# A change to a kernel

A Trainium2 kernel in Tile for eight cores. Each change is traced through the code before it is run; then its result is given, and at the end why.

## The inputs

From the reference program:

~~~python
kernel_name = 'mk_xattn_ffn_d1_seqx_r8_9993b8'
~~~

The reference program's inputs, by name, type and shape, before any split over the cores:

~~~text
x: bfloat16 [8, 256, 128]
ctx_512: bfloat16 [8, 256, 64]
L0_xattn_Wk: bfloat16 [128, 128]
L0_xattn_bk: bfloat16 [128]
L0_xattn_Wq: bfloat16 [128, 128]
L0_xattn_bq: bfloat16 [128]
L0_xattn_Wv: bfloat16 [128, 128]
L0_xattn_bv: bfloat16 [128]
L0_xattn_Wck: bfloat16 [64, 128]
L0_xattn_bck: bfloat16 [128]
L0_xattn_Wcq: bfloat16 [128, 128]
L0_xattn_bcq: bfloat16 [128]
L0_xattn_Wcv: bfloat16 [64, 128]
L0_xattn_bcv: bfloat16 [128]
L0_xattn_Wp: bfloat16 [128, 128]
L0_xattn_bp: bfloat16 [128]
L0_ffn_w12: bfloat16 [8, 256, 128]
L0_ffn_w3: bfloat16 [8, 128, 128]
L0_ffn_shared_w1: bfloat16 [512, 128]
L0_ffn_shared_w2: bfloat16 [512, 128]
L0_ffn_shared_w3: bfloat16 [128, 512]
L0_ffn_router_w: bfloat16 [8, 128]
L0_ffn_expert_bias: bfloat16 [8]
~~~

## The kernel

This version passes the check below.

~~~python
from concourse import mybir
F32 = mybir.dt.float32
BF16 = mybir.dt.bfloat16
I32 = mybir.dt.int32
AF = mybir.ActivationFunctionType
OP = mybir.AluOpType
ET = mybir.EngineType
SC = 1.0 / (8.0 ** 0.5)
def input_shard_spec():
    s = ("core_a", "core_b", "hbm")
    return {"x": (s, None, None), "ctx_512": (s, None, None)}
def kernel(tc, ins, outs):
    nc = tc.nc
    with (
        tc.sbuf_pool(name="cst", bufs=1) as cst,
        tc.sbuf_pool(name="wrk", bufs=2) as wrk,
        tc.sbuf_pool(name="pbuf", bufs=4) as pbuf,
        tc.psum_pool(name="psb", bufs=1) as psb,
        tc.psum_pool(name="psf", bufs=2) as psf,
        tc.psum_pool(name="psy", bufs=1) as psy,
        tc.manual_schedule(engines={ET.PE, ET.Activation, ET.DVE, ET.Pool, ET.SP}),
    ):
        V, G, S, T = nc.vector, nc.gpsimd, nc.scalar, nc.tensor
        def const(name, shape, dt=BF16):
            return cst.tile(shape, dt, name=name)
        def load(eng, name, src, shape):
            t = const(name, shape)
            eng.dma_start(out=t[:], in_=src)
            return t
        pad = const("pad", [128, 7, 128])
        V.memset(pad[:, 0:4], 0.0)
        def row(j, n, w=128):
            G.dma_start(out=pad[0:1, j, 0:w], in_=ins[n][:].unsqueeze(0))
            return pad[:, j]
        def mm(out, lhsT, rhs, start=True, stop=True, **kw):
            T.matmul(out, lhsT=lhsT, rhs=rhs, start=start, stop=stop, **kw)
        S.preload_act_table_set("exp_and_others")
        xt = load(nc.sync, "xt", ins["x"][0].rearrange("(a p) c -> p a c", p=128), [128, 2, 128])
        ctx = const("ctx", [128, 2, 128])
        wckv = const("wckv", [128, 2, 128])
        V.memset(ctx[:, :, 64:128], 0.0)
        V.memset(wckv[64:128], 0.0)
        wck, wcv = wckv[:, 0], wckv[:, 1]
        S.dma_start(out=ctx[:, :, 0:64], in_=ins["ctx_512"][0].rearrange("(j a) c -> j a c", a=2))
        wcq = load(nc.sync, "wcq", ins["L0_xattn_Wcq"][:, :], [128, 128])
        S.dma_start(out=wckv[0:64, 0], in_=ins["L0_xattn_Wck"][:, :])
        wk = load(nc.sync, "wk", ins["L0_xattn_Wk"][:, :], [128, 128])
        S.dma_start(out=wckv[0:64, 1], in_=ins["L0_xattn_Wcv"][:, :])
        wq = load(nc.sync, "wq", ins["L0_xattn_Wq"][:, :], [128, 128])
        wv = load(nc.sync, "wv", ins["L0_xattn_Wv"][:, :], [128, 128])
        wp = load(nc.sync, "wp", ins["L0_xattn_Wp"][:, :], [128, 128])
        ones = const("ones", [128, 128])
        G.memset(ones[:], 1.0)
        ident = const("ident", [128, 128])
        G.affine_select(
            out=ident[:], in_=ones[:], pattern=[[-1, 128]], compare_op=OP.is_equal, fill=0.0, base=0, channel_multiplier=1
        )
        slot = const("slot", [128, 4], I32)
        G.iota(slot[:], pattern=[[0, 4]], base=0, channel_multiplier=1)
        mcol = const("mcol", [128, 4], I32)
        G.iota(mcol[:], pattern=[[1, 4]], base=0, channel_multiplier=0)
        bcq = row(0, "L0_xattn_bcq")
        bcv = row(1, "L0_xattn_bcv")
        bq = row(2, "L0_xattn_bq")
        bv = row(3, "L0_xattn_bv")
        tri = const("tri", [128, 128])
        G.affine_select(
            out=tri[:], in_=ones[:], pattern=[[1, 128]], compare_op=OP.is_ge, fill=0.0, base=0, channel_multiplier=-1
        )
        qcx = [[const(f"qcx{t}{j}", [128, 2, 128]) for j in range(2)] for t in range(2)]
        qx = [const(f"qx{t}", [128, 4, 128]) for t in range(2)]
        mhalf = const("mhalf", [128, 1], F32)
        vx = [const(f"vx{t}", [128, 16, 9]) for t in range(2)]
        vc = const("vc", [128, 2, 16, 9])
        mask4 = const("mask4", [128, 4], F32)
        V.memset(mhalf[:], -0.5)
        V.memset(vc[:, :, :, 8:9], 1.0)
        for j in range(2):
            V.memset(qcx[0][j][:], 0.0)
        V.tensor_scalar(slot[:], slot[:], 3, 3, OP.logical_shift_right, OP.bitwise_and)
        V.tensor_tensor(mask4[:], slot[:], mcol[:], OP.is_equal)
        for t in range(2):
            V.memset(vx[t][:, :, 8:9], 1.0)
            V.memset(qx[t][:], 0.0)
        for j in range(2):
            V.memset(qcx[1][j][:], 0.0)
        V.memset(pad[:, 4:7], 0.0)
        big = [psb.tile([128, 2, 4, 128], F32, name=f"big{j}") for j in range(2)]
        wtile = big[0][:, 0].rearrange("p i q -> p (i q)")
        def warm(n, w=4):
            for _ in range(n):
                mm(wtile[:, 0 : 128 * w], ones[:], ones[:].unsqueeze(1).broadcast_to([128, w, 128]))
        warm(5)
        xn = [const(f"xn{a}", [128, 128]) for a in range(2)]
        mv1 = [const(f"mv1{a}", [128, 2], F32) for a in range(2)]
        rs1 = [const(f"rs1{a}", [128, 1], F32) for a in range(2)]
        def stats(src, mv, rs):
            st = wrk.tile([128, 6], F32, name="st")
            V.bn_stats(st[:], src)
            V.bn_aggr(mv[:], st[:])
            V.tensor_scalar(rs[:], mv[:, 1:2], 1e-5, None, OP.add)
            G.tensor_tensor(rs[:], rs[:], mhalf[:], OP.pow)
        def center(dst, src, mv, rs, eng=V):
            eng.tensor_scalar(dst, src, mv[:, 0:1], rs[:], OP.subtract, OP.mult)
        for a in range(2):
            stats(xt[:, a], mv1[a], rs1[a])
        center(xn[1][:], xt[:, 1], mv1[1], rs1[1], G)
        pcT = psf.tile([128, 2, 128], BF16, name="pcT", tag="f")
        for a in range(2):
            T.transpose(pcT[:, a], ctx[:, a], ident[:])
        warm(2, 2)
        ctxT = const("ctxT", [128, 2, 128])
        S.copy(ctxT[:], pcT[:])
        pkc = psf.tile([128, 256], F32, name="pkc", tag="f")
        mm(pkc[:], wck, ctxT[:].rearrange("c a j -> c (a j)"))
        kct = const("kct", [128, 256])
        S.copy(kct[:], pkc[:])
        warm(2, 2)
        kce = [const(f"kce{m}", [128, 256]) for m in range(4)]
        xnT = [const(f"xnT{a}", [128, 128]) for a in range(2)]
        def xpose(a):
            pT = psf.tile([128, 128], BF16, name="pT", tag="f")
            T.transpose(pT[:], xn[a][:], ident[:])
            V.tensor_copy(xnT[a][:], pT[:])
        def proj(dst, b, w, a):
            mm(dst, b, ones[:], stop=False)
            mm(dst, w, xnT[a][:], start=False)
        def values(dst, b, w, lhs):
            mm(dst, ones[:], b, stop=False)
            mm(dst, lhs, w, start=False)
        def mask(eng, dst, src, m):
            eng.tensor_scalar(dst[:], src, mask4[:, m : m + 1], None, OP.mult)
        center(xn[0][:], xt[:, 0], mv1[0], rs1[0])
        xpose(0)
        warm(2, 2)
        pqc0 = [psf.tile([128, 128], F32, name=f"pqc0{j}", tag="f") for j in range(2)]
        for j in range(2):
            mm(pqc0[j][:], bcq, ones[:], stop=False)
        for j in range(2):
            mm(pqc0[j][:], wcq[:], xnT[0][:], start=False)
        for i in range(2):
            S.copy(qcx[0][0][32 * i : 32 * i + 32, i], pqc0[0][32 * i : 32 * i + 32, :])
        mask(V, kce[0], kct[:], 0)
        for i in range(2, 4):
            V.tensor_copy(qcx[0][1][32 * i : 32 * i + 32, i - 2], pqc0[1][32 * i : 32 * i + 32, :])
        mask(V, kce[1], kct[:], 1)
        bank = [psy.tile([128, 512], F32, name=f"bank{t}") for t in range(2)]
        pvc = bank[0][:, 0:256].rearrange("k (a c) -> k a c", a=2)
        for a in range(2):
            values(pvc[:, a], bcv, wcv, ctxT[:, a])
        ke = [[const(f"ke{t}{m}", [128, 128]) for m in range(4)] for t in range(2)]
        kt = [const(f"kt{t}", [128, 128]) for t in range(2)]
        qt1 = const("qt1", [128, 128])
        qct1 = const("qct1", [128, 128])
        acc = [b[:, 0:288].rearrange("q (k i m d) -> q k i m d", k=2, i=4, m=4) for b in bank]
        yn = [const(f"yn{t}", [128, 2, 4, 4, 8]) for t in range(2)]
        def norm(t, kinds=slice(0, 2), ms=slice(0, 4)):
            src = acc[t][:, kinds, :, ms]
            rec = wrk.tile([128, 2, 4, 4], F32, name="rec", bufs=4)[:, kinds, :, ms]
            V.reciprocal(rec, src[:, :, :, :, 8])
            V.tensor_tensor(
                yn[t][:, kinds, :, ms], src[:, :, :, :, 0:8], rec.unsqueeze(4).broadcast_to([*rec.shape, 8]), OP.mult
            )
        class Unit:
            def __init__(self, t, kind, m):
                self.t, self.kind, self.m = t, kind, m
            def scores(self):
                t, m = self.t, self.m
                self.ps = big[units.index(self) % 2]
                for b in range(2):
                    if self.kind == 1:
                        l = kce[m][:, 128 * b : 128 * b + 128]
                        for j in range(2):
                            mm(self.ps[:, b, 2 * j : 2 * j + 2], l, qcx[t][j][:])
                    else:
                        mm(self.ps[:, b], ke[0][m + b][:] if t == 0 else ke[b][m][:], qx[t][:])
            def exp(self):
                self.p = pbuf.tile([128, 2, 4, 128], BF16, name="p", tag="p")
                S.activation(self.p[:], self.ps[:], AF.Exp, scale=SC)
            def causal(self):
                if self.kind == 0:
                    b0 = self.t
                    pf = self.p[:, b0:].rearrange("k b i q -> k (b i) q")
                    V.tensor_tensor(pf, pf, tri[:].unsqueeze(1).broadcast_to([128, 4 * (2 - b0), 128]), OP.mult)
            def pv(self):
                a, k, m, t = acc[self.t], self.kind, self.m, self.t
                for i in range(4):
                    for b in range(2):
                        if k == 0 and t == 0:
                            mm(a[:, 0, i, m + b], self.p[:, b, i], vx[0][:, 4 * i + m + b])
                        else:
                            v = vc[:, b, 4 * i + m] if k else vx[b][:, 4 * i + m]
                            mm(a[:, k, i, m], self.p[:, b, i], v, start=(b == 0), stop=(b == 1))
        units = [Unit(*k) for k in [(0, 1, 0), (0, 1, 1), (0, 1, 2), (0, 0, 0), (0, 0, 2), (0, 1, 3)]]
        units += [Unit(1, 0, m) for m in range(4)] + [Unit(1, 1, m) for m in range(4)]
        rwT = const("rwT", [128, 8])
        x1 = [b[:, 0:128] for b in bank]
        mv2 = [const(f"mv2{t}", [128, 2], F32) for t in range(2)]
        rs2 = [const(f"rs2{t}", [128, 1], F32) for t in range(2)]
        xfT = [const(f"xfT{t}", [128, 128]) for t in range(2)]
        sg = [const(f"sg{t}", [128, 8], F32) for t in range(2)]
        gate = [const(f"gate{t}", [128, 8]) for t in range(2)]
        gb = [[const(f"gb{t}{j}", [128, 4, 128]) for j in range(2)] for t in range(2)]
        mine = [const(f"mine{t}", [128, 128]) for t in range(2)]
        def proj_y(t):
            pyT = psf.tile([128, 128], F32, name="pyT", tag="f")
            for k in range(2):
                mm(pyT[:], yn[t][:, k].rearrange("q i m d -> q (i m d)"), ident[:], start=(k == 0), stop=(k == 1))
            yT = wrk.tile([128, 128], BF16, name="yT")
            V.tensor_copy(yT[:], pyT[:])
            mm(x1[t], ident[:], xt[:, t], stop=False, skip_group_check=True)
            mm(x1[t], ones[:], bp, start=False, stop=False, skip_group_check=True)
            return yT
        def res(t, yT):
            mm(x1[t], yT[:], wp[:], start=False, stop=False, skip_group_check=True)
        def ln2(t):
            xf = wrk.tile([128, 128], BF16, name="xf")
            center(xf[:], x1[t], mv2[t], rs2[t])
            return xf
        def xpose2(t, xf):
            pfT = psf.tile([128, 128], BF16, name="pfT", tag="f")
            T.transpose(pfT[:], xf[:], ident[:])
            V.tensor_copy(xfT[t][:], pfT[:])
        def router(t):
            pr = psf.tile([128, 2, 8], F32, name="pr", tag="f")
            mm(pr[:, 0], xfT[t][:], rwT[:])
            mm(pr[:, 1], ones[:], eb1[:, 0:8])
            return pr
        def top2(t, pr):
            s = sg[t]
            V.tensor_scalar(s[:], s[:], 0.5, 0.5, OP.mult, OP.add)
            sb = wrk.tile([128, 8], F32, name="sb")
            top = wrk.tile([128, 8], F32, name="top")
            V.tensor_tensor(sb[:], s[:], pr[:, 1], OP.add)
            V.max(top[:], sb[:])
            V.scalar_tensor_tensor(gate[t][:], sb[:], top[:, 1:2], s[:], OP.is_ge, OP.mult)
        def gates(t, j, eng):
            pg = psf.tile([128, 4, 128], F32, name="pg", tag="f")
            for e in range(4):
                mm(pg[:, e], gate[t][:, 4 * j + e : 4 * j + e + 1].broadcast_to([128, 128]), ident[:])
            eng(gb[t][j][:], pg[:])
        bk = [big[j][:, k] for j in range(2) for k in range(2)]
        def up(t, g, w, k):
            for j in range(4):
                mm(bk[k][:, j], s12T[:, w, j] if g == 0 else w12T[:, 4 * g - 4 + j, w], xfT[t][:])
        def silu(k):
            u = wrk.tile([128, 4, 128], BF16, name="u", bufs=4)
            S.activation(u[:], bk[k], AF.Silu)
            return u
        def evac(k):
            h = wrk.tile([128, 4, 128], BF16, name="h2", bufs=2)
            S.copy(h[:], bk[k])
            return h[:]
        def prod(u, h2):
            hh = wrk.tile([128, 4, 128], BF16, name="hh", bufs=6)
            V.tensor_tensor(hh[:], u[:], h2, OP.mult)
            return hh
        def gated(eng, t, g, hh):
            eng.tensor_tensor(hh[:], hh[:], gb[t][g - 1][:], OP.mult)
        def down(t, g, hh):
            for j in range(4):
                mm(
                    x1[t], hh[:, j], s3T[:, j] if g == 0 else w3T[:, 4 * g - 4 + j],
                    start=False, stop=False, skip_group_check=True,
                )
        units[0].scores()
        units[1].scores()
        bp = eb1 = rw = s12T = None
        for u, un in enumerate(units):
            if u == 12:
                S.activation(sg[0][:], pr[:, 0], AF.Tanh, scale=0.5)
            un.exp()
            if u == 0:
                mm(bank[1][:, 0:128], wk[:], xnT[0][:])
                proj(bank[1][:, 128:256], bq, wq[:], 0)
                V.tensor_copy(vc[:, :, :, 0:8], pvc.rearrange("k a (h d) -> k a h d", d=8))
                mask(V, kce[2], kct[:], 2)
                V.tensor_copy(kt[0][:], bank[1][:, 0:128])
                for m in range(2, 4):
                    mask(G, ke[0][m], kt[0][:], m)
                for i in range(4):
                    V.tensor_copy(qx[0][32 * i : 32 * i + 32, i], bank[1][32 * i : 32 * i + 32, 128:256])
                for m in range(2):
                    mask(V, ke[0][m], kt[0][:], m)
                xpose(1)
                s12T = const("s12T", [128, 2, 4, 128])
                for i, n in enumerate(("L0_ffn_shared_w1", "L0_ffn_shared_w2")):
                    nc.sync.dma_start_transpose(out=s12T[:, i].rearrange("p b h -> p (b h)"), in_=ins[n][:, :])
                w12T = const("w12T", [128, 8, 2, 128])
                nc.sync.dma_start_transpose(
                    out=w12T[:].rearrange("p e a h -> p (e a h)"), in_=ins["L0_ffn_w12"][:, :, :].rearrange("e h d -> (e h) d")
                )
                s3T = const("s3T", [128, 4, 128])
                nc.sync.dma_start_transpose(out=s3T[:], in_=ins["L0_ffn_shared_w3"][:, :])
                w3T = const("w3T", [128, 8, 128])
                nc.sync.dma_start_transpose(
                    out=w3T[:].rearrange("p e d -> p (e d)"), in_=ins["L0_ffn_w3"][:, :, :].rearrange("e d h -> (e d) h")
                )
            if u >= 1 and u != 7:
                units[u - 1].pv()
            if u == 6:
                norm(0)
            if u == 8:
                stats(x1[0], mv2[0], rs2[0])
            if u == 7:
                yT = proj_y(0)
            if u == 10:
                xpose2(0, xf)
            if u == 12:
                top2(0, pr)
                norm(1, slice(0, 1))
                norm(1, slice(1, 2), slice(0, 2))
            if u == 13:
                gates(0, 0, V.tensor_copy)
                gates(0, 1, V.tensor_copy)
            un.causal()
            if u + 2 < len(units):
                units[u + 2].scores()
            if u == 0:
                pv0 = psf.tile([128, 128], F32, name="pv0", tag="f")
                values(pv0[:], bv, wv[:], xnT[0][:])
                V.tensor_copy(vx[0][:, :, 0:8], pv0[:].rearrange("k (h d) -> k h d", d=8))
                mask(V, kce[3], kct[:], 3)
            if u == 1:
                mm(bank[1][:, 256:384], wk[:], xnT[1][:])
                proj(bank[1][:, 384:512], bq, wq[:], 1)
                V.tensor_copy(qt1[:], bank[1][:, 384:512])
                V.tensor_copy(kt[1][:], bank[1][:, 256:384])
                for i in range(4):
                    G.tensor_copy(qx[1][32 * i : 32 * i + 32, i], qt1[32 * i : 32 * i + 32, :])
                for m in range(2, 4):
                    mask(G, ke[1][m], kt[1][:], m)
                for m in range(2):
                    mask(V, ke[1][m], kt[1][:], m)
                bp = row(4, "L0_xattn_bp")
                eb1 = row(5, "L0_ffn_expert_bias", 8)
                rw = pad[:, 6]
                G.dma_start(out=pad[0:8, 6], in_=ins["L0_ffn_router_w"][:, :])
            if u == 5:
                pv1 = psf.tile([128, 128], F32, name="pv1", tag="f")
                values(pv1[:], bv, wv[:], xnT[1][:])
                V.tensor_copy(vx[1][:, :, 0:8], pv1[:].rearrange("k (h d) -> k h d", d=8))
            if u == 6:
                pqc1 = psf.tile([128, 128], F32, name="pqc1", tag="f")
                proj(pqc1[:], bcq, wcq[:], 1)
                V.tensor_copy(qct1[:], pqc1[:])
                for i in range(4):
                    G.tensor_copy(qcx[1][i // 2][32 * i : 32 * i + 32, i % 2], qct1[32 * i : 32 * i + 32, :])
            if u == 8:
                prw = psf.tile([128, 128], BF16, name="prw", tag="f")
                T.transpose(prw[:], rw, ident[:])
                V.tensor_copy(rwT[:], prw[:, 0:8])
            if u == 7:
                units[6].pv()
                res(0, yT)
            if u == 9:
                xf = ln2(0)
            if u == 10:
                pr = router(0)
        up(0, 0, 0, 0)
        up(0, 0, 1, 1)
        S.preload_act_table_set("silu_and_others")
        units[13].pv()
        norm(1, slice(1, 2), slice(2, 4))
        every = [const(f"every{t}", [128, 8, 128]) for t in range(2)]
        yT = proj_y(1)
        u00 = silu(0)
        up(0, 1, 0, 2)
        up(0, 1, 1, 3)
        res(1, yT)
        stats(x1[1], mv2[1], rs2[1])
        u01 = silu(2)
        up(0, 2, 0, 0)
        up(0, 2, 1, 2)
        h00 = prod(u00, bk[1])
        u02 = silu(0)
        h201 = evac(3)
        h202 = evac(2)
        xf = ln2(1)
        xpose2(1, xf)
        down(0, 0, h00)
        pr = router(1)
        up(1, 1, 0, 0)
        up(1, 1, 1, 1)
        up(1, 2, 0, 2)
        up(1, 2, 1, 3)
        h01 = prod(u01, h201)
        gated(G, 0, 1, h01)
        S.activation(sg[1][:], pr[:, 0], AF.Tanh, scale=0.5)
        top2(1, pr)
        u11 = silu(0)
        u12 = silu(2)
        h02 = prod(u02, h202)
        gated(G, 0, 2, h02)
        gates(1, 0, S.copy)
        gates(1, 1, S.copy)
        up(1, 0, 0, 0)
        h11 = prod(u11, bk[1])
        up(1, 0, 1, 1)
        u10 = silu(0)
        h12 = prod(u12, bk[3])
        down(0, 1, h01)
        gated(V, 1, 1, h11)
        down(1, 1, h11)
        down(0, 2, h02)
        S.copy(mine[0][:], x1[0])
        gated(V, 1, 2, h12)
        down(1, 2, h12)
        h10 = prod(u10, bk[1])
        down(1, 0, h10)
        V.tensor_copy(mine[1][:], x1[1])
        with tc.collective(replica_groups=[list(range(8))], shared_outs=[every[0][:], every[1][:]], sems=2) as cc:
            for t in range(2):
                cc.remote_dma_broadcast_einops(every[t][:], mine[t][:], remote_sem=cc.sems[t], repeat="R p f -> S p R f")
            for t in range(2):
                cc.wait_inc(cc.sems[t], 16, acquire=[every[t][:]])
                nc.sync.dma_start(
                    out=outs[0][:, 128 * t : 128 * t + 128, :].rearrange("r p c -> p r c"), in_=every[t][:]
                )
~~~

## The check

Each version is built for the chip and then run in the instruction-level simulator with its race detector on. The run must end, and the outputs must be finite and agree with the reference within bounds. A version can fail by a data race, a semaphore race, a deadlock, NaN or inf, wrong values, a read of memory that it has not written, or a refusal by the build. The simulator fills memory that was never written with NaN and refuses most reads of bytes that still belong to an earlier tile. Tile gives a tile its slot at its first write; tiles of one tag take their slots in the order in which the code first writes them, while other ready work may be reordered; a deadlock over slots is found when the kernel is built. The race detector takes semaphore waits and drains, with what follows from them, as order. Queue order serves between TensorE's matmuls and transposes, except in the row-tile case below; on another engine it does not order a compute instruction's write after an earlier compute instruction's read, whatever the distance. It also counts as data races, when nothing orders them, two engines on one PSUM bank and 32-partition quadrant, reads included; two matmuls from different row tiles of one tiling mode into one bank and quadrant; and two Pool instructions in which different Q7 cores both read or both write the same 16 partitions, the cores being counted from each operand's start partition. A wait on an engine's compute instruction covers its earlier compute instructions. Most reads of SBUF or PSUM bytes last written under another tensor's name are refused, padding included.

## Change 1, to the kernel above

~~~diff
--- before.py
+++ after.py
@@ -69,11 +69,9 @@
         )
         qcx = [[const(f"qcx{t}{j}", [128, 2, 128]) for j in range(2)] for t in range(2)]
         qx = [const(f"qx{t}", [128, 4, 128]) for t in range(2)]
-        mhalf = const("mhalf", [128, 1], F32)
         vx = [const(f"vx{t}", [128, 16, 9]) for t in range(2)]
         vc = const("vc", [128, 2, 16, 9])
         mask4 = const("mask4", [128, 4], F32)
-        V.memset(mhalf[:], -0.5)
         V.memset(vc[:, :, :, 8:9], 1.0)
         for j in range(2):
             V.memset(qcx[0][j][:], 0.0)
@@ -98,8 +96,7 @@
             st = wrk.tile([128, 6], F32, name="st")
             V.bn_stats(st[:], src)
             V.bn_aggr(mv[:], st[:])
-            V.tensor_scalar(rs[:], mv[:, 1:2], 1e-5, None, OP.add)
-            G.tensor_tensor(rs[:], rs[:], mhalf[:], OP.pow)
+            G.tensor_scalar(rs[:], mv[:, 1:2], 1e-5, -0.5, OP.add, OP.pow)
         def center(dst, src, mv, rs, eng=V):
             eng.tensor_scalar(dst, src, mv[:, 0:1], rs[:], OP.subtract, OP.mult)
         for a in range(2):
~~~

### Trace

1. The diff, in order.
 - Hunk 1 drops the `cst` tile `mhalf` ([128, 1] F32) and `V.memset(mhalf[:], -0.5)`. No PSUM bank, other pool tag or index is touched.
 - Hunk 2, in `stats`, drops the Vector add into `rs` and the Pool `tensor_tensor` pow. One Pool `tensor_scalar` takes their place: input `mv[:, 1:2]`, immediates 1e-5 and -0.5, ops add then pow, output `rs[:]`. The calls are for `rs1[0]`, `rs1[1]`, `rs2[0]` and `rs2[1]`.

2. Does anything still name `mhalf`? Its only reader was `G.tensor_tensor(rs[:], rs[:], mhalf[:], OP.pow)`, which hunk 2 removes. The `cst` pool gets smaller, and no reader is left without a writer.

3. Which waits leave with the memset? The Pool pow waited on Vector for `mhalf` and for the add. Vector's queue still holds `bn_stats` and `bn_aggr`, and the new Pool instruction reads `mv[:, 1:2]`, which `V.bn_aggr(mv[:], st[:])` writes. Tile traces that read after write and emits the wait. Vector's later memsets of `vc`, `qcx` and the rest keep their own readers, so none relied on `mhalf`.

4. Are the new operands legal on Pool? `rs` and `mv[:, 1:2]` are SBUF F32 [128, 1] columns, so the Trainium skill's rule (PSUM page) that GpSimd cannot touch PSUM is kept, even for `stats(x1[0], ...)`: the PSUM read stays in `V.bn_stats`. `mv[:, 1:2]` starts 4 bytes into an F32 row, aligned to its element. The instruction form, a two-op `tensor_scalar` on Pool, is already issued by `center(xn[1][:], xt[:, 1], mv1[1], rs1[1], G)`. The pow op on Pool was already issued as a `tensor_tensor`. Whether Pool takes pow in the second op of a `tensor_scalar` is not stated in the Trainium skill; the printed code shows both halves separately and nothing that refuses the combination.

5. Are the values the same? With variance v, the first op gives v + 1e-5 and the second raises it to -0.5. Operand order matters for pow: in the two-op form the running value is the left operand, as `center` shows with subtract (`src - mean`, then times `rs`). So the base is v + 1e-5 and the exponent is -0.5. For v = 1 the result is about 0.999995. v is never negative, so the base is at least about 1e-5 and the result at most about 316, finite. The F32 intermediate was stored to `rs` and reloaded before; now it stays inside the instruction, a rounding difference at most.

6. First trip, `stats(xt[:, 0], mv1[0], rs1[0])`: Vector runs `bn_stats`, `bn_aggr`; Pool waits, then writes `rs1[0]`. Second trip: `st` takes the other of two `wrk` slots, `mv1[1]` is filled, and Pool writes `rs1[1]`. Pool's `center` for a = 1 then reads `rs1[1]`. Could different Q7 cores see stale bytes? Both instructions start at partition 0 over 128 partitions, so core k writes and reads its own 16 partitions. Same-engine read after write is the relation the old pow had with this `center`; Tile tracks it as a dependency on `rs1[1]`. Vector's `center(xn[0][:], ...)` waits on Pool for `rs1[0]`.

7. Is there a write after read? Each `rs` is a distinct `cst` tile with one write now, where there were two, on two engines. `mv` is written once per tile, and both its readers (Pool, then `center`) follow. No later write to either exists, so there is no write-after-read pair.

8. Can the wait cycle under the manual schedule? At u == 8, Pool waits for `bn_aggr` of `mv2[0]`, which waits on `bn_stats` of `x1[0]`, after `res(0, yT)` at u == 7 on the tensor queue. None of these waits on a later Pool instruction: `qx[1]`, `ke[1]` and `qcx[1]` copies on Pool were queued earlier, at u = 1 and 6. Last trip, `stats(x1[1], mv2[1], rs2[1])`: Pool's next item, `gated(G, 0, 1, h01)`, comes after it, and `ln2(1)` on Vector needs only this result. Pool's position in each queue is the same slot the old pow occupied. The edge set is the old one minus one Vector hop, so no cycle forms.

9. Weighing: no race, slot, PSUM or value fault was found. The riskiest new access is the Pool `tensor_scalar` read of `mv[:, 1:2]`, ordered after `V.bn_aggr(mv[:], st[:])` by its traced dependency. The remaining doubt is acceptance of pow as an immediate op on Pool. The forecast is a pass.

Verdict before the run: it passes the check (chance of passing: 88 in 100).

### Result

The version was refused by the build.

~~~text
AssertionError: tensor_scalar on nc.gpsimd: op0=add and op1=pow must each be one of bypass, add, subtract, mult, max, min, is_equal, is_gt, is_ge, is_le, is_lt, the Pool engine's TENSOR_SCALAR op set (neuron-cc: NCC_IXCG966 "Instruction engine check failed (Pool)"; a bit-vector op pair is a Vector-engine-only form there, NCC_IBIR766). not_equal and the bit-vector ops run on nc.vector.tensor_scalar; divide, pow, mod and abs_max on neither engine's tensor_scalar
~~~

## Why change 1 failed

Another version passed the same check. Against the failing version:

~~~diff
--- before.py
+++ after.py
@@ -69,9 +69,11 @@
         )
         qcx = [[const(f"qcx{t}{j}", [128, 2, 128]) for j in range(2)] for t in range(2)]
         qx = [const(f"qx{t}", [128, 4, 128]) for t in range(2)]
+        mhalf = const("mhalf", [128, 1], F32)
         vx = [const(f"vx{t}", [128, 16, 9]) for t in range(2)]
         vc = const("vc", [128, 2, 16, 9])
         mask4 = const("mask4", [128, 4], F32)
+        V.memset(mhalf[:], -0.5)
         V.memset(vc[:, :, :, 8:9], 1.0)
         for j in range(2):
             V.memset(qcx[0][j][:], 0.0)
@@ -96,7 +98,8 @@
             st = wrk.tile([128, 6], F32, name="st")
             V.bn_stats(st[:], src)
             V.bn_aggr(mv[:], st[:])
-            G.tensor_scalar(rs[:], mv[:, 1:2], 1e-5, -0.5, OP.add, OP.pow)
+            V.tensor_scalar(rs[:], mv[:, 1:2], 1e-5, None, OP.add)
+            G.tensor_tensor(rs[:], rs[:], mhalf[:], OP.pow)
         def center(dst, src, mv, rs, eng=V):
             eng.tensor_scalar(dst, src, mv[:, 0:1], rs[:], OP.subtract, OP.mult)
         for a in range(2):
@@ -359,7 +362,7 @@
         S.preload_act_table_set("silu_and_others")
         units[13].pv()
         norm(1, slice(1, 2), slice(2, 4))
-        every = [const(f"every{t}", [128, 8, 128]) for t in range(2)]
+        every = [nc.dram_tensor(f"every{t}", [8, 128, 128], BF16) for t in range(2)]
         yT = proj_y(1)
         u00 = silu(0)
         up(0, 1, 0, 2)
@@ -406,11 +409,11 @@
         h10 = prod(u10, bk[1])
         down(1, 0, h10)
         V.tensor_copy(mine[1][:], x1[1])
-        with tc.collective(replica_groups=[list(range(8))], shared_outs=[every[0][:], every[1][:]], sems=2) as cc:
+        with tc.collective(replica_groups=[list(range(8))], shared_outs=[every[0][:, :, :], every[1][:, :, :]], sems=2) as cc:
             for t in range(2):
-                cc.remote_dma_broadcast_einops(every[t][:], mine[t][:], remote_sem=cc.sems[t], repeat="R p f -> S p R f")
+                cc.remote_dma_broadcast_einops(every[t][:, :, :], mine[t][:], remote_sem=cc.sems[t], repeat="R p f -> S R p f")
             for t in range(2):
-                cc.wait_inc(cc.sems[t], 16, acquire=[every[t][:]])
+                cc.wait_inc(cc.sems[t], 16, acquire=[every[t][:, :, :]])
                 nc.sync.dma_start(
-                    out=outs[0][:, 128 * t : 128 * t + 128, :].rearrange("r p c -> p r c"), in_=every[t][:]
+                    out=outs[0][:, 128 * t : 128 * t + 128, :], in_=every[t][:, :, :]
                 )
~~~

The refused line is `G.tensor_scalar(rs[:], mv[:, 1:2], 1e-5, -0.5, OP.add, OP.pow)` in `stats`. The message gives the rule: both ops of a `tensor_scalar` on `nc.gpsimd` must come from a set of bypass, add, subtract, mult, max, min and five comparisons. `op0=add` is in the set and `op1=pow` is not. The message adds that pow runs on neither engine's `tensor_scalar`, so the same fused form on Vector would not be accepted either.

The assertion concerns the op pair and the engine. Shapes, dtypes, waits and values do not enter it. `stats` is first called in `for a in range(2): stats(xt[:, a], mv1[a], rs1[a])`, so that call is likely where the build stopped; the message does not name the call.

The kernel before the change kept the two operations apart: the add as `V.tensor_scalar(..., 1e-5, None, OP.add)` and the power as `G.tensor_tensor(rs[:], rs[:], mhalf[:], OP.pow)`. The exponent had to be a tensor, which is why `mhalf` existed.

The repair restores both instructions and `mhalf` with its memset of -0.5. That cures the fault: the power is computed by an instruction form that the build accepts. The other hunks move `every` from SBUF to DRAM; the refusal does not turn on them, since the kernel printed first passes with `every` in SBUF.

On a chip. The build refuses this version, so no program exists and nothing reaches a chip.

The trace in hindsight. Step 4 went wrong. It asked whether Pool takes pow as the second op and closed on "nothing that refuses the combination". The absence of a rule was taken as permission. It also joined two separate precedents: `center` on Pool shows `tensor_scalar` with subtract and mult, and the old line shows pow in a `tensor_tensor`. Neither shows pow inside a `tensor_scalar`.

The printed code held a hint. A whole tile, `mhalf`, was filled with -0.5 so that pow could run as `tensor_tensor`, although `tensor_scalar` with immediates is used elsewhere, on Vector. That suggests the scalar form was unavailable, without proving it; the exact op set appears in the message.

Step 8 misspoke in saying that the edge set loses only one Vector hop: the `mhalf` edge goes too. It also said that `ln2(1)` needs only the Pool result, although its `center` reads `x1[1]` and `mv2[1]` as well. Neither slip bears on the refusal. Step 9 named the right doubt and still forecast a pass, which the verdict put at 88 in 100.

To carry over. When a change fuses a `tensor_tensor` op into a `tensor_scalar`, check the op against that instruction form on that engine; pow accepted in one form on Pool does not show that it is accepted in the other.
